# A change to a kernel

A Trainium2 kernel in raw Bass. Each change is traced through the code before it is run; then its result is given, and at the end why.

## The inputs

From the reference program:

~~~python
kernel_name = 'mk_recurrent_d2_jaxref_r4_91b905'
~~~

The reference program's inputs, by name, type and shape:

~~~text
L0_attn_x: float32 [4, 2048, 256]
L0_attn_w_qkv: float32 [768, 256]
L0_attn_w_out: float32 [256, 256]
L0_attn_b_out: float32 [256]
L0_ffn_gate_w: float32 [16, 256]
L0_ffn_We1: float32 [16, 127, 256]
L0_ffn_be1: float32 [16, 127]
L0_ffn_We3: float32 [16, 127, 256]
L0_ffn_be3: float32 [16, 127]
L0_ffn_We2: float32 [16, 255, 128]
L0_ffn_be2: float32 [16, 255]
L0_ffn_Ws1: float32 [255, 256]
L0_ffn_bs1: float32 [255]
L0_ffn_Ws3: float32 [255, 256]
L0_ffn_bs3: float32 [255]
L0_ffn_Ws2: float32 [255, 256]
L0_ffn_bs2: float32 [255]
L1_attn_W_q: float32 [256, 256]
L1_attn_W_k: float32 [256, 256]
L1_attn_W_v: float32 [256, 256]
L1_attn_W_o: float32 [256, 256]
L1_attn_gn_weight: float32 [256]
L1_attn_gn_bias: float32 [256]
L1_ffn_w_gate: float32 [704, 256]
L1_ffn_w_up: float32 [704, 256]
L1_ffn_w_down: float32 [256, 704]
~~~

## The kernel

This version passes the check below. Parts that the changes do not touch are left out, as marked.

~~~python
from contextlib import ExitStack
import numpy as np
import concourse.bass as bass
from concourse import mybir
ALU = mybir.AluOpType
ACT = mybir.ActivationFunctionType
AX = mybir.AxisListType.X
F32, F16, BF16, I32 = mybir.dt.float32, mybir.dt.float16, mybir.dt.bfloat16, mybir.dt.int32
P = 128
D = 256
C = D // P
BATCH, SEQ = 4, 2048
TOK = BATCH * SEQ
TILES = TOK // P
TB = SEQ // P
G = 4
GROUPS = TILES // G
H, DH = 16, 16
E, TOPK = 16, 2
# ... lines 20 to 22 left out
SLOT_TILES = (TOK * TOPK + E * (P - 1)) // P + 1
# ... lines 24 to 28 left out
SUB = 64
# ... lines 30 to 32 left out
Y_SCALE, ST_SCALE = 2.0 ** -4, 2.0 ** -8
WS = 64.0
EPS_LN, EPS_T, EPS_DEN, EPS_GN = 1e-5, 1e-6, 1e-6, 1e-5
LAG = 2
EXPERT_TILES = 2
EXPERT_LAG = 6
PACK = {}
# ... lines 40 to 47 left out
BIAS = {"e": (0, E * EB), "s13": (E * EB, 2 * SINTER), "s2": (E * EB + 2 * SINTER, OUTW),
# ... lines 49 to 57 left out
class Tile:
    def __init__(self, n, slot, pair, slot4=None):
        self.n, self.slot, self.pair, self.slot4 = n, slot, pair, slot4
def done4(t):
    return t.n + 5
def done(t):
    return t.n + (LAG + 1)
def prev(t):
    return t.n + LAG
def free(t):
    return t.n + 1
def landed(t):
    return 16 * t.pair + 16
def slot_free(t):
    return 16 * t.pair
def pipeline(eng, count, stages, slots=LAG):
    depth = max(skew for skew, _ in stages)
    start = depth + slots + (count - depth) % slots
    def step(i, c):
        for skew, stage in stages:
            k = c - skew
            if i is None and 0 <= k < count:
                stage(Tile(k, k % LAG, k // LAG, k % slots))
            elif i is not None:
                stage(Tile(slots * i + k, k % LAG, slots // LAG * i + k // LAG, k % slots))
    for s in range(min(start, count)):
        step(None, s)
    if count > start:
        with eng.Fori(0, (count - start) // slots) as i:
            for r in range(slots):
                step(i, start + r)
    for s in range(count, count + depth):
        step(None, s)
def unrolled(count, stages):
    depth = max(skew for skew, _ in stages)
    for s in range(count + depth):
        for skew, stage in stages:
            if 0 <= s - skew < count:
                stage(Tile(s - skew, (s - skew) % LAG, (s - skew) // LAG))
# ... lines 97 to 105 left out
    def sb(self, name, shape, dt=F32):
        return self.enter_context(self.nc.sbuf_tensor(f"{self.name}_{name}", shape, dt))
    def sem(self, name):
        self.used.append(self.nc.alloc_semaphore(name=f"{self.name}_{name}"))
        return self.used[-1]
    def sems(self, names):
        return [self.sem(n) for n in names.split()]
    def slot_sems(self, name):
        return [self.sem(f"{name}{u}") for u in range(LAG)]
def prime(eng, *sems):
    for s in sems:
        eng.sem_inc(s, LAG)
def through(eng, passed):
    eng.sem_inc(passed, 1)
def split3(pe, out, lhs, rhs, first, last):
    pairs = ((0, 0), (1, 0), (0, 1))
# ... lines 122 to 129 left out
        s_const, s_hi, s_lo, s_fill, s_after = ph.sems("const hi lo fill after")
# ... lines 131 to 161 left out
def as_float32(xT):
    return xT[:].rearrange("p t c m -> p t (c m)").bitcast(F32)
# ... lines 164 to 177 left out
        s_stats, s_mv, s_ve, s_rstd, s_xn, s_hi, s_lo, s_tr, s_ev, s_pass, s_dpass = ph.sems(
            "stats mv ve rstd xn hi lo tr ev pass dpass")
# ... lines 180 to 306 left out
def phase_norm_fp4(nc, ps, x_dram, mhalf, xT_all, xq_T):
    with Phase(nc, "normB") as ph:
# ... lines 309 to 320 left out
        s_stats, s_mv, s_ve, s_rstd, s_shift, s_xn, s_hi, s_lo, s_pass = ph.sems(
# ... lines 322 to 326 left out
        def _(sp):
            def load(t):
# ... lines 329 to 396 left out
        def _(act):
            prime(act, s_xn, s_hi)
            fq.prime_act(act)
            def normalise(t):
# ... lines 401 to 403 left out
                for k in range(G):
                    ins = act.activation(xn[:, t.slot, k], xin[:, t.slot4, k], ACT.Identity,
                                         scale=rstd[:, t.slot, k:k + 1], bias=shift[:, t.slot, k:k + 1])
# ... lines 407 to 417 left out
    def __init__(self, ph, name, width, scale, work=None, rstep=None):
        self.width, self.blocks, self.scale_out = width, width // BLK, scale
        sb = lambda n, w, dt=F32: ph.sb(f"{name}_{n}", [P, LAG, w], dt)
# ... lines 421 to 488 left out
        act.activation(out, self.shaped(t, out), ACT.Copy, scale=self.scale_out).then_inc(self.hi, 1)
# ... lines 490 to 500 left out
def phase_fp4_weights(nc, ps, w_dram, ident, GU, DN):
    gu_tiles, dn_tiles = 2 * FF // P, D // P
    gu_steps = gu_tiles * D // FF
    steps = gu_steps + dn_tiles
    with Phase(nc, "fp4w") as ph:
# ... lines 506 to 511 left out
        s_fill, s_turn, s_evac = ph.sems("fill turn evac")
# ... lines 513 to 523 left out
        def _(dve):
# ... lines 525 to 528 left out
            def scale(t):
                dve.wait_ge(s_win[t.n], 16)
                fq.dve_amax(dve, t, win[:, t.n])
                fq.dve_step(dve, t)
                fq.dve_reciprocal(dve, t)
                fq.dve_scale(dve, t, win[:, t.n])
# ... lines 535 to 556 left out
        def _(act):
# ... lines 558 to 565 left out
            for n, (dst, tiles) in enumerate(groups):
                act.wait_ge(s_turn, n + 1)
                src = banks[n % len(banks)][:, 0:len(tiles) * P]
                if n >= 2 * C:
                    src = src.rearrange("p (c m) -> p c m", m=D)
                act.activation(dst, src, ACT.Copy).then_inc(s_evac, 1)
def phase_ffn(nc, ps, xq_T, GU, DN):
    half, both = FF // 2, 2 * FF // P
    with Phase(nc, "ffn") as ph:
# ... lines 575 to 578 left out
        gate = [ps[:, 2 * k, 0:half] for k in range(2)]
# ... lines 580 to 584 left out
        s_down, s_g, s_pass = ph.sems("down g pass")
# ... lines 586 to 598 left out
        def _(pe):
            prime(pe, *s_up)
            pe.sem_inc(s_down, 4)
            def project(k):
                def stage(t):
                    x = xq_T[:, bass.ds(t.n, 1)].rearrange("p o c m -> p (o c) m")
                    pe.wait_ge(s_h[k], prev(t))
                    for n, bank in ((0, gate[k]), (1, upp[k])):
                        cols = slice(n * FF + k * half, n * FF + (k + 1) * half)
                        for c in range(C):
                            ins = split3(pe, bank, (x[:, c], x[:, C + c]), (GU[:, c, 0, cols], GU[:, c, 1, cols]),
                                         c == 0, c == C - 1)
                    ins.then_inc(s_up[k], 1)
# ... lines 612 to 621 left out
        def _(act):
            fq.prime_act(act)
            prime(act, *s_th, s_g)
            def sigmoid(k):
                def stage(t):
                    act.wait_ge(s_up[k], done(t))
                    act.wait_ge(s_h[k], free(t))
                    act.activation(th[:, t.slot, k], gate[k], ACT.Silu, scale=1 / WS).then_inc(s_th[k], 1)
# ... lines 630 to 643 left out
        def _(dve):
            fq.prime_dve(dve)
            prime(dve, *s_h)
            def swish(k):
                def stage(t):
                    u = t.slot
                    dve.wait_ge(s_th[k], done(t))
                    dve.wait_ge(fq.v, free(t))
                    dve.scalar_tensor_tensor(h[:, u, k * half:(k + 1) * half], th[:, u, k], 1 / WS, upp[k],
                                             ALU.mult, ALU.mult).then_inc(s_h[k], 1)
# ... lines 654 to 671 left out
def phase_route(nc, ps, scores, consts, w_lo, w_hi, pos_lo, pos_hi, tile_expert):
    tri, ones, rev, tile_start = consts
    with Phase(nc, "route") as ph:
        eq, cand, hot1, rest, hit, pos = (ph.sb(n, [P, TILES, E]) for n in "eq cand hot1 rest hit pos".split())
        hit16 = ph.sb("hit16", [P, TILES, E], F16)
        m1, m2, c1, c2, a, b = (ph.sb(n, [P, TILES]) for n in "m1 m2 c1 c2 a b".split())
        total, count, before = ph.sb("total", [P, E, TILES]), ph.sb("count", [P, E, TILES]), ph.sb("before", [P, E, TILES])
# ... lines 679 to 700 left out
        def _(dve):
# ... lines 702 to 750 left out
            pairs, n_pairs = te[:].rearrange("p (n k) -> p k n", k=EXPERT_TILES), SLOT_TILES // EXPERT_TILES
# ... lines 752 to 757 left out
def phase_dense(nc, ps, xT_all, w0, bias, ones2, khalf, kv_sum, pos_lo, pos_hi, tok_id, perm_dram, z_dram, e_dram, E16):
    s13, s2 = 2 * SINTER, OUTW
    ZLAG = 5
    with Phase(nc, "dense") as ph:
# ... lines 762 to 771 left out
        junk = ph.sb("junk", [P, LAG, 2, D])
        sums2, se = ph.sb("sums2", [P, LAG, 2]), ph.sb("se", [P, LAG, 2])
        ss = [sums2[:, u, 0:1] for u in range(LAG)]
# ... lines 775 to 779 left out
        s_store = ph.slot_sems("store")
# ... lines 781 to 790 left out
        def _(sp):
            sp.wait_ge(s_zfill, 2)
            sp.dma_start(perm_dram.rearrange("(p t) o -> p (t o)", p=P), zero_rows[:]).then_inc(s_clear, 16)
            def store(t):
# ... lines 795 to 855 left out
        def _(act):
            prime(act, s_vhi, s_ke, s_kr, s_th, s_khi, s_sq, s_hhi, s_zc, s_zsq)
            act.wait_ge(s_zfill, 2)
            def nonlinear(t):
# ... lines 860 to 870 left out
                act.activation(ke[:, u], kr[:, u], ACT.Exp, scale=-1.0).then_inc(s_ke, 1)
            def key_hi(t):
# ... lines 873 to 878 left out
                act.activation(junk[:, t.slot, 0, 0:SINTER], hs[t.slot][:, 1:D], ACT.Square,
                               accum_out=ss[t.slot]).then_inc(s_sq, 1)
# ... lines 881 to 884 left out
            def z_out(t):
                act.wait_ge(s_z, done(t))
                act.wait_ge(s_store[t.slot], slot_free(t))
                act.activation(zs[t.slot][:, 1:D], zp[t.slot], ACT.Copy, scale=1 / WS).then_inc(s_zc, 1)
                act.wait_ge(s_time, t.n + ZLAG + 1)
                act.wait_ge(s_zsq, free(t))
                act.activation(junk[:, t.slot, 1, 0:OUTW], zp[t.slot], ACT.Square, scale=1 / WS,
                               accum_out=ssz[t.slot]).then_inc(s_zsq, 1)
            def expert_hi(t):
                if t.slot4 == 0:
                    act.wait_ge(s_eload, 16 * (t.n // 4) + 16)
                    part = E16[:, bass.ds(t.n // 4, 1), 0, 0:EW].rearrange("p o k -> p (o k)")
                    act.activation(part, e_stage[:], ACT.Copy, scale=WS).then_inc(s_ehi, 1)
            pipeline(act, TILES, [(7, z_out), (10, expert_hi), (3, hidden_hi), (2, key_hi), (1, nonlinear)], 4)
        @block.vector
        def _(dve):
            prime(dve, s_vlo, s_kmax, s_kp, s_u, s_s, s_klo, s_hlo, s_hT)
            dve.sem_inc(s_kvadd, 1)
            dve.memset(v16[:, :, 0, :, P:P + 2], 1.0).then_inc(s_fill, 1)
            dve.memset(v16[:, :, 1, :, P:P + 2], 0.0).then_inc(s_fill, 1)
            dve.memset(kv_sum[:], 0.0).then_inc(s_fill, 1)
            dve.memset(zero_rows[:], 0.0).then_inc(s_zfill, 1)
            dve.wait_ge(s_fill, 3)
            def elementwise(t):
                u = t.slot
                dve.wait_ge(s_kr, done(t))
                dve.scalar_tensor_tensor(v16[:, u, 1, :, 0:P], kvp[u][:, D:2 * D].rearrange("p (c m) -> p c m", c=C),
                                         1 / WS, v16[:, u, 0, :, 0:P], ALU.mult, ALU.subtract).then_inc(s_vlo, 1)
# ... lines 913 to 923 left out
            def key_lo(t):
                dve.wait_ge(s_khi, done(t))
                dve.tensor_tensor(k16[:, t.slot, 1], kp[:, t.slot], k16[:, t.slot, 0], ALU.subtract).then_inc(s_klo, 1)
            def hidden_lo(t):
                dve.wait_ge(s_hhi, done(t))
                dve.tensor_tensor(hs16[:, t.slot, 1], hs[t.slot], hs16[:, t.slot, 0], ALU.subtract).then_inc(s_hlo, 1)
# ... lines 930 to 940 left out
            def expert_lo(t):
                if t.slot4 == 0:
                    dve.wait_ge(s_ehi, t.n // 4 + 1)
                    hi, lo = (E16[:, bass.ds(t.n // 4, 1), k, 0:EW].rearrange("p o k -> p (o k)") for k in range(2))
                    dve.scalar_tensor_tensor(lo, e_stage[:], WS, hi, ALU.mult, ALU.subtract).then_inc(s_elo, 1)
# ... lines 946 to 952 left out
        def _(pool):
# ... lines 954 to 956 left out
            def times(n):
# ... lines 958 to 966 left out
                pool.tensor_scalar(se[:, u], sums2[:, u], 1.0, EPS_T, ALU.add, ALU.max).then_inc(s_te, 1)
                pool.wait_ge(s_te, n + LAG + 1)
                first = 0 if n < TILES else 1
                pool.tensor_tensor(rows[:, u, first:2, 0], se[:, u, first:2], khalf[1][:, first:2], ALU.pow).then_inc(s_time, 1)
            def scatter(t):
                if t.n >= LAG:
                    pool.wait_ge(s_scat[t.slot], 2 * slot_free(t))
# ... lines 974 to 984 left out
def phase_perm(nc, ps, perm_dram, perm_T, ident32, kv_sum, kvm16, blocks, heads):
    rows = SLOT_TILES - P
    with Phase(nc, "perm") as ph:
        pr = ph.sb("pr", [P, 2, P])
        tmp = ph.sb("tmp", [P, BATCH, C, KVW])
        s_load, s_tr, s_step, s_out = ph.sems("load tr step out")
# ... lines 991 to 1018 left out
def phase_experts(nc, ps, E16, B16, ones2, ident, power, perm_T, tile_expert, x16_dram, rows_dram):
# ... lines 1020 to 1022 left out
    with Phase(nc, "experts") as ph:
# ... lines 1024 to 1031 left out
        junk = ph.sb("junk", [P, LAG, 2, U, D])
        ss, so = ph.sb("ss", [P, LAG, U]), ph.sb("so", [P, LAG, U])
        se = ph.sb("se", [P, LAG, 2, U])
        (s_pass, s_turn, s_gT, s_up, s_th, s_u, s_s, s_sq, s_te, s_time, s_hhi, s_hlo, s_turn2, s_hT, s_down,
         s_oc, s_osq, s_teo, s_one, s_spass) = ph.sems(
            "pass turn gT up th u s sq te time hhi hlo turn2 hT down oc osq teo one spass")
        s_gather, s_store = ph.slot_sems("gather"), ph.slot_sems("store")
# ... lines 1039 to 1044 left out
        def _(sp):
            by_pair = rows_dram.rearrange("(t k p) d -> t p k d", k=U, p=P)
            def store(t):
# ... lines 1048 to 1055 left out
        def _(pool):
            prime(pool, s_time)
            pool.wait_ge(s_one, 1)
            def gather(t):
                pool.wait_ge(s_gather[t.slot], U * slot_free(t))
                pool.wait_ge(s_turn, free(t))
                through(pool, s_pass)
                for k in range(U):
                    pool.indirect_dma_start(g16[:, t.slot, k], None, x16_dram,
                                            bass.IndirectOffsetOnAxis(ap=perm_T[:, t.n * U + k:t.n * U + k + 1], axis=0)
                                            ).then_inc(s_gather[t.slot], 16)
            def times(n):
# ... lines 1068 to 1075 left out
                which = slice(0 if n < count else 1, 2)
                pool.tensor_tensor(rows[:, u, which, :, 0], se[:, u, which], power[:, which], ALU.pow).then_inc(s_time, 1)
# ... lines 1078 to 1083 left out
        def _(pe):
# ... lines 1085 to 1095 left out
            def turn(t):
                pe.wait_ge(s_gather[t.slot], U * landed(t))
# ... lines 1098 to 1114 left out
            def turn2(t):
                pe.wait_ge(s_hlo, done(t))
                pe.wait_ge(s_hhi, done(t))
                pe.wait_ge(s_hT, prev(t))
# ... lines 1119 to 1135 left out
        def _(act):
            prime(act, s_th, s_sq, s_hhi, s_oc, s_osq)
            def gate(t):
                act.wait_ge(s_up, done(t))
                act.wait_ge(s_u, free(t))
                act.activation(th[:, t.slot], hp[t.slot][:, :, 0:INTER], ACT.Tanh, scale=0.5 / WS).then_inc(s_th, 1)
            def square(t):
# ... lines 1143 to 1145 left out
                for k in range(U):
                    ins = act.activation(junk[:, t.slot, 0, k, 0:INTER], hs[t.slot][:, k, 1:width], ACT.Square,
                                         accum_out=ss[:, t.slot, k:k + 1])
# ... lines 1149 to 1153 left out
            def output(t):
# ... lines 1155 to 1157 left out
                act.wait_ge(s_store[t.slot], slot_free(t))
                act.activation(os[t.slot][:, :, 1:D], op[t.slot], ACT.Copy, scale=1 / WS).then_inc(s_oc, 1)
                for k in range(U):
                    ins = act.activation(junk[:, t.slot, 1, k, 0:OUTW], op[t.slot][:, k], ACT.Square, scale=1 / WS,
                                         accum_out=so[:, t.slot, k:k + 1])
# ... lines 1163 to 1165 left out
        def _(dve):
# ... lines 1167 to 1169 left out
            def hidden_clamp(t):
                dve.wait_ge(s_sq, done(t))
                dve.wait_ge(s_time, free(t))
                dve.tensor_scalar(se[:, t.slot, 0], ss[:, t.slot], 1.0, EPS_T, ALU.add, ALU.max).then_inc(s_te, 1)
            def out_clamp(t):
                dve.wait_ge(s_osq, done(t))
                dve.wait_ge(s_time, t.n + OLAG + 1)
                dve.tensor_scalar(se[:, (t.slot + OLAG) % LAG, 1], so[:, t.slot], 1.0, EPS_T, ALU.add, ALU.max).then_inc(s_teo, 1)
# ... lines 1178 to 1189 left out
            def hidden_lo(t):
                dve.wait_ge(s_hhi, done(t))
                dve.tensor_tensor(hs16[:, t.slot, 1], hs[t.slot], hs16[:, t.slot, 0], ALU.subtract).then_inc(s_hlo, 1)
# ... lines 1193 to 1202 left out
def phase_attention(nc, ps, xT_all, w0, bias, ones2, ident, kvm16):
    U = 2
    N, count = U * P, TILES // U
    with Phase(nc, "attn") as ph:
# ... lines 1207 to 1212 left out
        (s_q, s_qn, s_qe, s_qm, s_qp, s_qhi, s_qlo, s_num, s_den, s_rden, s_o, s_ohi, s_olo, s_turn, s_oT, s_out,
         s_so) = ph.sems("q qn qe qm qp qhi qlo num den rden o ohi olo turn oT out so")
# ... lines 1215 to 1220 left out
        def _(pe):
# ... lines 1222 to 1232 left out
            def numerators(t):
                pe.wait_ge(s_qlo, done(t))
                pe.wait_ge(s_qhi, done(t))
                pe.wait_ge(s_o, prev(t))
# ... lines 1237 to 1244 left out
            def turn(t):
                pe.wait_ge(s_olo, done(t))
                pe.wait_ge(s_ohi, done(t))
                pe.wait_ge(s_oT, prev(t))
# ... lines 1249 to 1266 left out
        def _(act):
            prime(act, s_qn, s_qe, s_qhi, s_ohi, s_oT, s_so)
            def negative(t):
                act.wait_ge(s_q, done(t))
                act.wait_ge(s_qm, free(t))
                act.activation(qn[:, t.slot], qps[t.slot], ACT.Relu, scale=-1 / WS).then_inc(s_qn, 1)
                act.wait_ge(s_qn, done(t))
                act.wait_ge(s_qp, free(t))
                act.activation(qe[:, t.slot], qn[:, t.slot], ACT.Exp, scale=-1.0).then_inc(s_qe, 1)
# ... lines 1276 to 1287 left out
            def result(t):
                act.wait_ge(s_out, done(t))
                act.activation(as_float32(xT_all)[:, bass.ds(t.n * U, U)], ops[t.slot], ACT.Copy, scale=1 / WS).then_inc(s_so, 1)
            pipeline(act, count, [(9, result), (7, out_T), (5, out_hi), (1, negative), (2, query_hi)])
        @block.vector
        def _(dve):
            prime(dve, s_qm, s_qp, s_den, s_rden, s_o)
# ... lines 1295 to 1313 left out
                for k in range(U):
                    for c in range(C):
                        ins = dve.tensor_tensor(o[:, u, k, c * P:(c + 1) * P].rearrange("p (h m) -> p h m", m=DH),
                                                nps[:, k, c, 0:P].rearrange("p (h m) -> p h m", m=DH),
                                                rden[:, u, k, c].unsqueeze(2).to_broadcast([P, HB, DH]), ALU.mult)
                ins.then_inc(s_o, 1)
            pipeline(dve, count, [(4, divide), (1, query)])
        @block.gpsimd
        def _(pool):
            prime(pool, s_qlo, s_olo)
            def query_lo(t):
                pool.wait_ge(s_qhi, done(t))
                pool.wait_ge(s_num, free(t))
                pool.tensor_tensor(q16[:, t.slot, 1], qp[:, t.slot], q16[:, t.slot, 0], ALU.subtract).then_inc(s_qlo, 1)
            def out_lo(t):
                pool.wait_ge(s_ohi, done(t))
# ... lines 1330 to 1490 stand in the diff
def ago(t, back):
    return t.n + (WRAP + 1 - back)
def prime_wrap(eng, *sems):
    for s in sems:
        eng.sem_inc(s, WRAP)
def phase_retention(nc, ps, xT_all, w1, tables, ident, ystat, yT_all):
    parity, causal, kdecay, qdecay, sdecay, keep_state = tables
    DIAG, U = 2 * D + DH, 3
    with Phase(nc, "ret") as ph:
        vpad = ph.sb("vpad", [P, U, 2 * DIAG], F16)
        v16 = ph.sb("v16", [P, U, SUBS, 2, D], F16)
        kd = ph.sb("kd", [P, U, D])
        kd16 = ph.sb("kd16", [P, U, 2, D], F16)
        kx16 = ph.sb("kx16", [P, U, 2, C, SUBS, 2, SUB], F16)
        qd = ph.sb("qd", [P, U, C, P])
        q16 = ph.sb("q16", [P, U, 2, C, P], F16)
# ... lines 1507 to 1511 left out
        (s_fill, s_zero, s_kv, s_q, s_vhi, s_vlo, s_kd, s_qd, s_kdhi, s_kdlo, s_qhi, s_qlo, s_turn, s_kx, s_u, s_t0, s_r1,
         s_t1, s_r0, s_sthi, s_stlo, s_s, s_p, s_phi, s_plo, s_y, s_yev, s_stat, s_pass, s_spass) = ph.sems(
            "fill zero kv q vhi vlo kd qd kdhi kdlo qhi qlo turn kx u t0 r1 t1 r0 sthi stlo s p phi plo y yev stat pass spass")
        s_vx = [ph.sem(f"vx{n}") for n in range(U)]
# ... lines 1516 to 1518 left out
        kt, vps = ([ps[:, 4 + u, at:at + D] for u in range(U)] for at in (0, D))
# ... lines 1520 to 1523 left out
        def own_heads(u, part, e):
            at = e * DIAG + part * D
            return vpad[:, u, at:at + D].rearrange("p (g x m) -> p g x m", x=2, m=DH)[:, :, 0]
# ... lines 1527 to 1530 left out
        def _(sp):
            def spread(t):
                sp.wait_ge(s_y, ago(t, 3))
                through(sp, s_spass)
                sp.wait_ge(s_vlo, after(t))
                sp.wait_ge(s_vhi, after(t))
                for s in range(SUBS):
                    for e in range(2):
                        src = vpad[s * SUB:(s + 1) * SUB, t.slot4, e * 2 * D:(e + 1) * 2 * D]
                        dst = v16[e * SUB:(e + 1) * SUB, t.slot4, s].rearrange("p k d -> p (k d)")
                        sp.dma_start(dst, src).then_inc(s_vx[t.slot4], 16)
            pipeline(sp, TILES, [(3, spread)], 3)
        @block.tensor
        def _(pe):
            prime_wrap(pe, s_kv, s_q, s_turn, s_u, s_s, s_y)
            def scores(t):
# ... lines 1547 to 1553 left out
                for c in range(C):
                    for s in range(SUBS):
                        for n, (a, b) in enumerate(passes):
                            for r in range(4):
                                rows = slice(32 * r, 32 * r + 32)
# ... lines 1559 to 1565 left out
            def turn(t):
# ... lines 1567 to 1570 left out
                for part in range(2):
                    for c in range(C):
                        at = (part * C + c) * P
                        ins = pe.transpose(turned[:, at:at + P], kd16[:, t.slot4, part, c * P:(c + 1) * P], ident[:])
                ins.then_inc(s_turn, 1)
            def updates(t):
# ... lines 1577 to 1581 left out
                for c in range(C):
                    for n, (a, b) in enumerate(passes):
                        for r in range(4):
                            for s in range(SUBS):
                                rows = slice(s * SUB, (s + 1) * SUB)
                                at = c * P + 32 * r
# ... lines 1588 to 1643 left out
        def _(act):
            prime_wrap(act, s_vhi, s_kdhi, s_qhi, s_kx, s_phi, s_sthi, s_yev)
            act.wait_ge(s_zero, 2)
            def keep_result(t):
                act.wait_ge(s_y, after(t))
                act.activation(yT_all[:, bass.ds(t.n, 1)].rearrange("p o c m -> p (o c) m"), yps, ACT.Copy,
                               scale=1 / Y_SCALE).then_inc(s_yev, 1)
# ... lines 1651 to 1660 left out
            def keys_T(t):
                act.wait_ge(s_turn, after(t))
                act.wait_ge(s_s, ago(t, 3))
                src = turned.rearrange("p (k j) -> p k j", j=SUB)
# ... lines 1665 to 1747 left out
        def _(pool):
            prime_wrap(pool, s_kdlo, s_qlo, s_plo, s_stlo)
            def keys_lo(t):
                pool.wait_ge(s_kdhi, after(t))
                pool.tensor_tensor(kd16[:, t.slot4, 1], kd[:, t.slot4], kd16[:, t.slot4, 0],
                                   ALU.subtract).then_inc(s_kdlo, 1)
            def queries_lo(t):
                u = t.slot4
                pool.wait_ge(s_qhi, after(t))
                pool.tensor_tensor(q16[:, u, 1], qd[:, u], q16[:, u, 0], ALU.subtract).then_inc(s_qlo, 1)
# ... lines 1758 to 1763 left out
            def states_lo(t):
                u = t.slot4
                pool.wait_ge(s_sthi, after(t))
                pool.tensor_tensor(st16[:, u, 1], state[:, u], st16[:, u, 0], ALU.subtract).then_inc(s_stlo, 1)
            pipeline(pool, TILES, [(4, states_lo), (2, keys_lo), (3, queries_lo), (4, scores_lo)], 3)
def phase_group_norm(nc, ps, ystat, gn, blocks32, mhalf, affine):
    BC = BATCH * C
    with Phase(nc, "gn") as ph:
        agg = ph.sb("agg", [P, BC, 2])
        m, d, e, ve, rstd = (ph.sb(n, [P, BC]) for n in "m d e ve rstd".split())
        s_step, s_mean, s_e, s_var, s_ve, s_rstd, s_pass = ph.sems("step mean e var ve rstd pass")
# ... lines 1775 to 1808 left out
        def _(pool):
            pool.wait_ge(s_ve, 1)
            pool.tensor_tensor(rstd[:], ve[:], mhalf[:, 0:BC], ALU.pow).then_inc(s_rstd, 1)
def phase_output(nc, ps, yT_all, affine, w1, x1_dram, g1_all, out_dram):
    with Phase(nc, "out") as ph:
        y16 = ph.sb("y16", [P, LAG, 2, C, G, P], F16)
        yn = ph.sb("yn", [P, LAG, C, G, P])
        x1 = ph.sb("x1", [P, LAG, G, D])
        prod = ph.sb("prod", [P, LAG, G, D])
        s_yn, s_hi, s_lo, s_o, s_prod, s_x = ph.sems("yn hi lo o prod x")
        s_in, s_store = ph.slot_sems("in"), ph.slot_sems("store")
# ... lines 1820 to 1822 left out
        def _(sp):
            def load(t):
                sp.wait_ge(s_x, free(t))
                sp.dma_start(x1[:, t.slot], token_groups(x1_dram)[t.n]).then_inc(s_in[t.slot], 16)
            def store(t):
# ... lines 1828 to 1830 left out
            for u in range(LAG):
                sp.wait_ge(s_store[u], 16 * (GROUPS // LAG))
        @block.vector
        def _(dve):
# ... lines 1835 to 1844 left out
            def add(t):
                dve.wait_ge(s_o, done(t))
                dve.wait_ge(s_in[t.slot], landed(t))
                dve.wait_ge(s_store[t.slot], slot_free(t))
# ... lines 1849 to 1851 left out
                dve.tensor_tensor(prod[:, t.slot], prod[:, t.slot], x1[:, t.slot], ALU.add).then_inc(s_x, 1)
# ... lines 1853 to 1862 left out
        def _(pool):
            prime(pool, s_lo)
            def part_lo(t):
                pool.wait_ge(s_hi, done(t))
                pool.wait_ge(s_o, free(t))
                pool.tensor_tensor(y16[:, t.slot, 1], yn[:, t.slot], y16[:, t.slot, 0], ALU.subtract).then_inc(s_lo, 1)
            pipeline(pool, GROUPS, [(1, part_lo)])
        @block.tensor
        def _(pe):
            prime(pe, s_o)
# ... lines 1873 to 1881 left out
            pipeline(pe, GROUPS, [(1, project)])
def program(nc, a):
    scratch = lambda n, shape, dt=F32: nc.dram_tensor(n, shape, dt, kind="Internal").ap()
    x16_dram = scratch("x16_dram", [TOK, 2 * D], F16)
    perm_dram = scratch("perm_dram", [SLOT_TILES * P, 1])
    z_dram, x1_dram = (scratch(n, [TOK, D]) for n in ("z_dram", "x1_dram"))
    rows_dram = scratch("rows_dram", [SLOT_TILES * P, D])
    b_dram = scratch("b_dram", [2, 1, BIASW], F16)
    with Phase(nc, "all") as keep:
# ... lines 1891 to 1893 left out
        mhalf = keep.sb("mhalf", [P, 2 * G])
        xT_all = keep.sb("xT_all", [P, TILES, 2 * C, P], F16)
# ... lines 1896 to 1898 left out
        with Phase(nc, "moe0") as keep0:
# ... lines 1900 to 1905 left out
            w_lo, w_hi = keep0.sb("w_lo", [P, TILES]), keep0.sb("w_hi", [P, TILES])
            pos_lo, pos_hi = keep0.sb("pos_lo", [P, TILES], I32), keep0.sb("pos_hi", [P, TILES], I32)
            tile_expert = keep0.sb("tile_expert", [1, SLOT_TILES // EXPERT_TILES + EXPERT_LAG], I32)
            kv_sum = keep0.sb("kv_sum", [P, BATCH, C, P + 2])
            with Phase(nc, "l0") as l0:
                W = l0.sb("W", [P, C, 2, PACKW], F16)
                kvm16 = l0.sb("kvm16", [P, BATCH, 2, C, KVW], F16)
                perm_T = l0.sb("perm_T", [P, SLOT_TILES], I32)
                B16 = l0.sb("B16", [P, BIASW], F16)
                scores = l0.sb("scores", [P, TILES, E])
                def bias(name):
                    at, width = BIAS[name]
                    return B16[:, at:at + width]
                def w0(name, c, part, lo=0, n=None):
                    at, width = PACK[name]
                    return W[:, c, part, at + lo:at + lo + (width if n is None else n)]
# ... lines 1922 to 1925 left out
                phase_split_weights(nc, "weights0", [(dst[:], a[name]) for dst, name in constants],
                                    [(a["w_pack0"][c], W[:, c, 0], W[:, c, 1]) for c in range(C)] +
                                    [(a["b_pack"], b16[:, 0], b16[:, 1])],
                                    [(mhalf[:, 0:G], -0.5), (mhalf8[:], -0.5), (mhalf[:, G:2 * G], 0.5), (B16[:], 0.0)],
                                    [[(b_dram[part].rearrange("o (p k) -> (o p) k", p=BIAS_ROWS), b16[:, part])
                                      for part in range(2)],
                                     [(B16[32 * part:32 * part + 1, :], b_dram[part]) for part in range(2)]])
                phase_norm(nc, "normA", ps, a["x"], ident, mhalf, xT_all, x16_dram,
                           lambda c, part: w0("gate", c, part), scores)
                phase_route(nc, ps, scores, (tri, ones, rev, tile_start), w_lo, w_hi, pos_lo, pos_hi, tile_expert)
                with Phase(nc, "moe") as moe:
                    E16 = moe.sb("E16", [P, E, 2, EW + 1], F16)
                    phase_dense(nc, ps, xT_all, w0, bias, ones2, (ident, mhalf[:, G:2 * G]), kv_sum, pos_lo, pos_hi,
                                tok_id, perm_dram, z_dram, a["e_pack"], E16)
                    phase_perm(nc, ps, perm_dram, perm_T, ident32, kv_sum, kvm16, blocks, heads)
# ... lines 1941 to 1947 stand in the diff
        xq_T = l1.sb("xq_T", [P, TILES, 2 * C, P], F16)
        phase_norm_fp4(nc, ps, x1_dram, mhalf, xT_all, xq_T)
        with Phase(nc, "w1") as w1:
            GU = w1.sb("GU", [P, C, 2, 2 * FF], F16)
            DN = w1.sb("DN", [P, 2 * FF // P + FFC, D], F16)
            phase_fp4_weights(nc, ps, a["w_fp4"], ident, GU, DN)
            phase_ffn(nc, ps, xq_T, GU, DN)
        with Phase(nc, "l1b") as l1:
            yT_all = as_float32(xT_all).rearrange("p t (c m) -> p t c m", c=C)
            W1 = l1.sb("W1", [P, C, 2, PACK1W], F16)
            ystat = l1.sb("ystat", [P, C, TILES, 6])
            affine = l1.sb("affine", [P, 2, BATCH * C])
            gn = l1.sb("gn", [P, 2, C])
            def w1(name, c, part, lo=0, n=None):
                at, width = PACK1[name]
                return W1[:, c, part, at + lo:at + lo + (width if n is None else n)]
            with Phase(nc, "tables") as tb:
# ... lines 1965 to 1971 left out
                phase_split_weights(nc, "weights1", [(dst[:], a[name]) for dst, name in tables],
                                    [(a["w_pack1"][c], W1[:, c, 0], W1[:, c, 1]) for c in range(C)])
                phase_retention(nc, ps, xT_all, w1, (parity, causal, kdecay, qdecay, sdecay, keep_state), ident,
                                ystat, yT_all)
            phase_group_norm(nc, ps, ystat, gn, blocks2[:, 0:P], mhalf8, affine)
            phase_output(nc, ps, yT_all, affine, w1, x1_dram, as_float32(xq_T), a["out"])
def host_layout(i):
# ... lines 1979 to 1983 left out
    out["w_pack0"] = chunks(np.concatenate([
        T("L0_ffn_gate_w"), wqkv[D:3 * D].T, wqkv[0:D].T, T("L0_attn_w_out"),
        T("L0_ffn_Ws1"), T("L0_ffn_Ws3"), T("L0_ffn_Ws2")], axis=1))
    b = lambda n: np.asarray(i[n])
    out["b_pack"] = np.concatenate([
        np.concatenate([b("L0_ffn_be1"), b("L0_ffn_be3"), b("L0_ffn_be2")], axis=1).reshape(-1),
        b("L0_ffn_bs1"), b("L0_ffn_bs3"), b("L0_ffn_bs2"), b("L0_attn_b_out")]).reshape(BIAS_ROWS, -1)
    p, f = np.arange(P)[:, None], np.float32
    w13 = np.concatenate([b("L0_ffn_We1"), b("L0_ffn_We3")], axis=1).transpose(0, 2, 1).reshape(E, C, P, -1)
    out["e_pack"] = np.concatenate([w13[:, 0], w13[:, 1], b("L0_ffn_We2").transpose(0, 2, 1)], axis=2)
    side_by_side = lambda w: w.reshape(-1, P, w.shape[1]).transpose(1, 0, 2).reshape(P, -1)
    out["w_fp4"] = np.concatenate([side_by_side(np.concatenate([b("L1_ffn_w_gate"), b("L1_ffn_w_up")])),
                                   side_by_side(b("L1_ffn_w_down"))], axis=1)
    out["c_ident32"] = np.eye(P, dtype=f)
    out["c_blocks"] = np.tile((p // DH == p.T // DH).astype(f), (1, C))
    out["w_pack1"] = chunks(np.concatenate([T("L1_attn_W_k"), T("L1_attn_W_v"), T("L1_attn_W_q"), T("L1_attn_W_o")],
                                           axis=1))
    out["gn"] = np.stack([b("L1_attn_gn_weight").reshape(C, P).T, b("L1_attn_gn_bias").reshape(C, P).T], axis=1)
# ... lines 2002 to 2025 left out
def kernel(**inputs):
# ... lines 2027 to 2034 left out
    result = run_bass_kernel_spmd(nc, [arrays], core_ids=[0])
    return result.results[0]["out"].reshape(BATCH, SEQ, D)
~~~

## The check

Each version is built for the chip and then run in the instruction-level simulator with its race detector on. The run must end, and the outputs must be finite and agree with the reference within bounds. A version can fail by a data race, a semaphore race, a deadlock, NaN or inf, wrong values, a read of memory that it has not written, or a refusal by the build. The simulator fills memory that was never written with NaN and refuses most reads of bytes that still belong to an earlier tile.

## Change 1, to the kernel above

~~~diff
--- before.py
+++ after.py
@@ -1330,161 +1330,168 @@
                 pool.wait_ge(s_turn, free(t))
                 pool.tensor_tensor(o16[:, t.slot, 1], o[:, t.slot], o16[:, t.slot, 0], ALU.subtract).then_inc(s_olo, 1)
             pipeline(pool, count, [(5, out_lo), (2, query_lo)])
-def phase_combine(nc, x_dram, s_all, z_dram, rows_dram, w_lo, w_hi, pos_lo, pos_hi, mhalf, x1_dram):
+def phase_combine(nc, x_dram, s_all, z_dram, rows_dram, w_lo, w_hi, pos_lo, pos_hi, x1_dram):
     with Phase(nc, "combine") as ph:
         big = lambda n, slots=LAG: ph.sb(n, [P, slots, G, D])
         xin, zin, sig = (big(n) for n in "xin zin sig".split())
         oa, ob, y = (big(n, 4) for n in "oa ob y".split())
         small = lambda n: ph.sb(n, [P, LAG, 3, G])
-        head, headsq, ss, diff, norm = (small(n) for n in "head headsq ss diff norm".split())
-        wn, weight = ph.sb("wn", [P, LAG, G]), ph.sb("weight", [P, LAG, G])
-        junk = ph.sb("junk", [P, 3, G, D])
-        ib = ph.sb("ib", [P, LAG, 2, G], I32)
+        headsq, ss, diff, norm = (small(n) for n in "headsq ss diff norm".split())
+        grow, weight = ph.sb("grow", [P, LAG, G]), ph.sb("weight", [P, LAG, G])
+        junk = ph.sb("junk", [P, LAG, G, D])
+        power = ph.sb("power", [P, 3, G])
         s_in, s_ga, s_gb, s_store = (ph.slot_sems(n) for n in ("in", "ga", "gb", "store"))
-        s_ib, s_pass = ph.sems("ib pass")
-        s_ss, s_head, s_sqr, s_diff, s_max, s_norm = ([ph.sem(f"{n}{k}") for k in range(3)]
-                                                      for n in ("ss", "head", "sqr", "diff", "max", "norm"))
-        s_wn, s_weight, s_y1, s_y1t, s_y2, s_y3, s_gate, s_sg, s_x1 = ph.sems("wn weight y1 y1t y2 y3 gate sg x1")
+        s_ss = [None] + [ph.sem(f"ss{k}") for k in (1, 2)]
+        s_fill, s_grow, s_growth, s_sqr, s_diff, s_max, s_norm = ph.sems("fill grow growth sqr diff max norm")
+        s_weight, s_y1, s_y1t, s_y2, s_y3, s_gate, s_sg, s_x1 = ph.sems("weight y1 y1t y2 y3 gate sg x1")
         block = ph.enter_context(nc.Block())
         views = [token_groups(d) for d in (x_dram, z_dram, x1_dram)]
+        steps = range(GROUPS + 4)
+        def group(n):
+            return Tile(n, n % LAG, n // LAG, n % 4) if 0 <= n < GROUPS else None
+        def live(i):
+            have = [k for k in range(3) if group(i - 1 - k)]
+            return slice(have[0], have[-1] + 1) if have else None
         @block.sync
         def _(sp):
             def load(t):
-                sp.wait_ge(s_x1, t.n + 3)
+                if t.n >= LAG:
+                    sp.wait_ge(s_x1, t.n - LAG + 1)
                 for dst, src in ((xin, views[0]), (zin, views[1])):
                     sp.dma_start(dst[:, t.slot], src[t.n]).then_inc(s_in[t.slot], 16)
             def store(t):
-                sp.wait_ge(s_x1, done4(t))
+                sp.wait_ge(s_x1, t.n + 1)
                 sp.dma_start(views[2][t.n], sig[:, t.slot]).then_inc(s_store[t.slot], 16)
-            pipeline(sp, GROUPS, [(0, load), (2, store)])
+            unrolled(GROUPS, [(0, load), (2, store)])
             for u in range(LAG):
                 sp.wait_ge(s_store[u], 16 * (GROUPS // LAG))
         @block.gpsimd
         def _(pool):
-            prime(pool, s_ib, *s_norm)
+            pool.memset(power[:], -0.5).then_inc(s_fill, 1)
+            pool.wait_ge(s_fill, 1)
             def gather(t):
-                pool.wait_ge(s_ga[t.slot], G * slot_free(t))
-                pool.wait_ge(s_gb[t.slot], G * slot_free(t))
-                pool.wait_ge(s_y2, t.n + 1)
-                pool.tensor_copy(ib[:, t.slot, 0], pos_lo[:, bass.ds(t.n * G, G)])
-                pool.tensor_copy(ib[:, t.slot, 1], pos_hi[:, bass.ds(t.n * G, G)]).then_inc(s_ib, 1)
-                pool.wait_ge(s_ib, done(t))
-                through(pool, s_pass)
-                rows_of(t, 0, oa, s_ga)
-            def rows_of(t, which, dst, landed_on):
-                for k in range(G):
-                    pool.indirect_dma_start(
-                        dst[:, t.slot4, k], None, rows_dram,
-                        bass.IndirectOffsetOnAxis(ap=ib[:, t.slot, which, k:k + 1], axis=0)).then_inc(landed_on[t.slot], 16)
-            def gather_second(t):
-                rows_of(t, 1, ob, s_gb)
-            def root(k):
-                def stage(t):
-                    pool.wait_ge(s_max[k], done(t))
-                    pool.wait_ge(*((s_y2, t.n + 3), (s_y3, free(t)), (s_gate, free(t)))[k])
-                    pool.tensor_tensor(norm[:, t.slot, k], diff[:, t.slot, k], mhalf[:, 0:G], ALU.pow).then_inc(s_norm[k], 1)
-                return stage
-            pipeline(pool, GROUPS, [(0, gather), (1, root(0)), (0, gather_second), (2, root(1)), (3, root(2))], 4)
+                if t.n >= 4:
+                    pool.wait_ge(s_y2, t.n - 3)
+                for pos, dst, arrived in ((pos_lo, oa, s_ga), (pos_hi, ob, s_gb)):
+                    pool.wait_ge(arrived[t.slot], 16 * G * t.pair)
+                    for k in range(G):
+                        at = bass.IndirectOffsetOnAxis(ap=pos[:, t.n * G + k:t.n * G + k + 1], axis=0)
+                        pool.indirect_dma_start(dst[:, t.slot4, k], None, rows_dram, at).then_inc(arrived[t.slot], 16)
+            def roots(i):
+                u, which = i % LAG, live(i)
+                pool.wait_ge(s_max, i)
+                if group(i - 4):
+                    pool.wait_ge(s_y2, i - 3)
+                if group(i - 5):
+                    pool.wait_ge(s_y3, i - 4)
+                    pool.wait_ge(s_gate, i - 5)
+                pool.tensor_tensor(norm[:, u, which], diff[:, u, which], power[:, which], ALU.pow).then_inc(s_norm, 1)
+            for i in steps:
+                if group(i):
+                    gather(group(i))
+                if live(i):
+                    roots(i)
         @block.scalar
         def _(act):
-            prime(act, *s_ss, s_gate)
-            def squares(t, k, src, scale):
-                act.wait_ge(s_ss[k], prev(t))
+            def squares(t, k, i):
                 for g in range(G):
-                    kw = {} if scale is None else {"scale": scale(g)}
-                    ins = act.activation(junk[:, k, g, 1:D], src[:, t.slot4, g, 1:D], ACT.Square,
-                                         accum_out=ss[:, t.slot, k, g:g + 1], **kw)
+                    ins = act.activation(junk[:, k - 1, g, 1:D], y[:, t.slot4, g, 1:D], ACT.Square,
+                                         accum_out=ss[:, i % LAG, k, g:g + 1])
                 ins.then_inc(s_ss[k], 1)
-            def first(t):
-                act.wait_ge(s_ga[t.slot], G * landed(t))
-                act.wait_ge(s_diff[0], free(t))
-                squares(t, 0, oa, lambda g: w_lo[:, bass.ds(t.n * G + g, 1)])
-            def second(t):
-                act.wait_ge(s_y2, done4(t))
-                act.wait_ge(s_diff[1], free(t))
-                squares(t, 1, y, None)
-            def third(t):
-                act.wait_ge(s_y3, done(t))
-                act.wait_ge(s_diff[2], free(t))
-                squares(t, 2, y, None)
-            def gate(t):
-                act.wait_ge(s_norm[2], done(t))
+            def gate(t, i):
+                act.wait_ge(s_norm, i - 1)
                 act.wait_ge(s_store[t.slot], slot_free(t))
                 for g in range(G):
                     ins = act.activation(sig[:, t.slot, g], y[:, t.slot4, g], ACT.Silu,
-                                         scale=norm[:, t.slot, 2, g:g + 1])
+                                         scale=norm[:, (i - 1) % LAG, 2, g:g + 1])
                 ins.then_inc(s_gate, 1)
-            pipeline(act, GROUPS, [(1, first), (4, gate), (2, second), (3, third)], 4)
+            for i in steps:
+                if group(i - 4):
+                    gate(group(i - 4), i)
+                if i > LAG and live(i - LAG):
+                    act.wait_ge(s_diff, i - LAG)
+                if group(i - 2):
+                    act.wait_ge(s_y2, i - 1)
+                    squares(group(i - 2), 1, i)
+                if group(i - 3):
+                    act.wait_ge(s_y3, i - 2)
+                    squares(group(i - 3), 2, i)
         @block.vector
         def _(dve):
-            prime(dve, *s_head, *s_sqr, *s_diff, *s_max, s_wn, s_weight, s_y1, s_y1t, s_y3, s_sg)
-            dve.sem_inc(s_y2, 4)
-            dve.sem_inc(s_x1, 4)
-            def squared_head(t, k):
-                dve.wait_ge(s_head[k], done(t))
-                dve.tensor_tensor(headsq[:, t.slot, k], head[:, t.slot, k], head[:, t.slot, k], ALU.mult).then_inc(s_sqr[k], 1)
-            def inner(k):
-                def stage(t):
-                    u = t.slot
-                    dve.wait_ge(s_sqr[k], done(t))
-                    dve.wait_ge(s_ss[k], done(t))
-                    dve.wait_ge(s_norm[k], free(t))
-                    dve.tensor_tensor(diff[:, u, k], headsq[:, u, k], ss[:, u, k], ALU.subtract).then_inc(s_diff[k], 1)
-                    dve.wait_ge(s_diff[k], done(t))
-                    dve.tensor_scalar(diff[:, u, k], diff[:, u, k], EPS_T, None, ALU.max).then_inc(s_max[k], 1)
-                return stage
-            def first(t):
-                u = t.slot
-                dve.wait_ge(s_ga[u], G * landed(t))
-                dve.tensor_tensor(wn[:, u], oa[:, t.slot4, :, 0], w_lo[:, bass.ds(t.n * G, G)], ALU.mult).then_inc(s_wn, 1)
-                dve.wait_ge(s_wn, done(t))
-                dve.tensor_scalar(head[:, u, 0], wn[:, u], 1.0, None, ALU.add).then_inc(s_head[0], 1)
-                squared_head(t, 0)
-            def second(t):
+            def first(t, i):
+                u = i % LAG
+                w = w_lo[:, t.n * G:(t.n + 1) * G]
+                dve.wait_ge(s_ga[t.slot], G * landed(t))
+                dve.scalar_tensor_tensor(grow[:, u], oa[:, t.slot4, :, 0], 2.0, w, ALU.mult, ALU.add).then_inc(s_grow, 1)
+                dve.wait_ge(s_grow, t.n + 1)
+                if i > LAG:
+                    dve.wait_ge(s_norm, i - LAG)
+                dve.tensor_tensor(headsq[:, u, 0], grow[:, u], w, ALU.mult).then_inc(s_growth, 1)
+                dve.wait_ge(s_growth, t.n + 1)
+                dve.tensor_scalar(diff[:, u, 0], headsq[:, u, 0], 1.0, EPS_T, ALU.add, ALU.max)
+            def second(t, i):
                 u, v = t.slot, t.slot4
-                dve.wait_ge(s_norm[0], done(t))
-                dve.tensor_tensor(weight[:, u], norm[:, u, 0], w_lo[:, bass.ds(t.n * G, G)], ALU.mult).then_inc(s_weight, 1)
-                dve.wait_ge(s_weight, done(t))
-                dve.wait_ge(s_x1, t.n + 1)
+                dve.wait_ge(s_norm, i - 1)
+                first_norm = norm[:, (i - 1) % LAG, 0]
+                dve.tensor_tensor(weight[:, u], first_norm, w_lo[:, t.n * G:(t.n + 1) * G], ALU.mult).then_inc(s_weight, 1)
+                dve.wait_ge(s_weight, t.n + 1)
+                if t.n >= 4:
+                    dve.wait_ge(s_gate, t.n - 3)
                 for g in range(G):
                     ins = dve.tensor_scalar(y[:, v, g], oa[:, v, g], weight[:, u, g:g + 1], None, ALU.mult)
                 ins.then_inc(s_y1, 1)
-                dve.wait_ge(s_y1, done(t))
-                dve.tensor_tensor(y[:, v, :, 0], y[:, v, :, 0], norm[:, u, 0], ALU.add).then_inc(s_y1t, 1)
-                dve.wait_ge(s_y1t, done(t))
+                dve.wait_ge(s_y1, t.n + 1)
+                dve.tensor_tensor(y[:, v, :, 0], y[:, v, :, 0], first_norm, ALU.add).then_inc(s_y1t, 1)
+                dve.wait_ge(s_y1t, t.n + 1)
                 dve.wait_ge(s_gb[u], G * landed(t))
                 for g in range(G):
-                    ins = dve.scalar_tensor_tensor(y[:, v, g], ob[:, v, g], w_hi[:, bass.ds(t.n * G + g, 1)],
+                    ins = dve.scalar_tensor_tensor(y[:, v, g], ob[:, v, g], w_hi[:, t.n * G + g:t.n * G + g + 1],
                                                    y[:, v, g], ALU.mult, ALU.add)
                 ins.then_inc(s_y2, 1)
-                dve.wait_ge(s_y2, done4(t))
-                dve.tensor_copy(head[:, u, 1], y[:, v, :, 0]).then_inc(s_head[1], 1)
-                squared_head(t, 1)
-            def third(t):
+            def third(t, i):
                 u, v = t.slot, t.slot4
-                dve.wait_ge(s_norm[1], done(t))
-                dve.wait_ge(s_ss[1], done(t))
+                dve.wait_ge(s_norm, i - 1)
+                dve.wait_ge(s_ss[1], t.n + 1)
                 dve.wait_ge(s_in[u], 2 * landed(t))
                 for g in range(G):
-                    ins = dve.scalar_tensor_tensor(y[:, v, g], y[:, v, g], norm[:, u, 1, g:g + 1], zin[:, u, g],
+                    ins = dve.scalar_tensor_tensor(y[:, v, g], y[:, v, g], norm[:, (i - 1) % LAG, 1, g:g + 1], zin[:, u, g],
                                                    ALU.mult, ALU.add)
                 ins.then_inc(s_y3, 1)
-                dve.wait_ge(s_y3, done(t))
-                dve.tensor_copy(head[:, u, 2], y[:, v, :, 0]).then_inc(s_head[2], 1)
-                squared_head(t, 2)
             def result(t):
-                u, v = t.slot, t.slot4
-                dve.wait_ge(s_gate, done(t))
-                dve.tensor_tensor(sig[:, u], s_all[:, bass.ds(t.n * G, G)], sig[:, u], ALU.mult).then_inc(s_sg, 1)
-                dve.wait_ge(s_sg, done(t))
+                u = t.slot
+                dve.wait_ge(s_gate, t.n + 1)
+                dve.tensor_tensor(sig[:, u], s_all[:, t.n * G:(t.n + 1) * G], sig[:, u], ALU.mult).then_inc(s_sg, 1)
+                dve.wait_ge(s_sg, t.n + 1)
                 dve.tensor_tensor(sig[:, u], sig[:, u], xin[:, u], ALU.add).then_inc(s_x1, 1)
-            pipeline(dve, GROUPS, [(1, first),
-                                  (2, second),
-                                  (3, third),
-                                  (1, inner(0)),
-                                  (4, result),
-                                  (2, inner(1)),
-                                  (3, inner(2))], 4)
+            def inner(i):
+                u, made = i % LAG, 0
+                pairs = [(k, group(i - 1 - k)) for k in (1, 2) if group(i - 1 - k)]
+                for k, t in pairs:
+                    dve.wait_ge((s_y2, s_y3)[k - 1], t.n + 1)
+                    time = y[:, t.slot4, :, 0]
+                    ins = dve.tensor_tensor(headsq[:, u, k], time, time, ALU.mult)
+                which = slice(pairs[0][0], pairs[-1][0] + 1)
+                ins.then_inc(s_sqr, 1)
+                dve.wait_ge(s_sqr, i - 1)
+                for k, t in pairs:
+                    dve.wait_ge(s_ss[k], t.n + 1)
+                dve.tensor_tensor(diff[:, u, which], headsq[:, u, which], ss[:, u, which], ALU.subtract).then_inc(s_diff, 1)
+                dve.wait_ge(s_diff, i)
+                dve.tensor_scalar(diff[:, u, which], diff[:, u, which], EPS_T, None, ALU.max).then_inc(s_max, 1)
+            for i in steps:
+                if group(i - 2):
+                    second(group(i - 2), i)
+                if group(i - 3):
+                    third(group(i - 3), i)
+                if group(i - 1):
+                    first(group(i - 1), i)
+                if group(i - 4):
+                    result(group(i - 4))
+                if i == 1:
+                    dve.sem_inc(s_diff, 1)
+                    dve.sem_inc(s_max, 1)
+                if group(i - 2) or group(i - 3):
+                    inner(i)
 WRAP = 8
 def after(t):
     return t.n + (WRAP + 1)
@@ -1941,7 +1948,7 @@
                     phase_experts(nc, ps, E16, B16, ones2, ident, mhalf[:, G:2 * G].rearrange("p (k u) -> p k u", k=2), perm_T,
                                   tile_expert, x16_dram, rows_dram)
                 phase_attention(nc, ps, xT_all, w0, bias, ones2, ident, kvm16)
-            phase_combine(nc, a["x"], as_float32(xT_all), z_dram, rows_dram, w_lo, w_hi, pos_lo, pos_hi, mhalf, x1_dram)
+            phase_combine(nc, a["x"], as_float32(xT_all), z_dram, rows_dram, w_lo, w_hi, pos_lo, pos_hi, x1_dram)
         layer1(nc, a, ps, ident, mhalf, mhalf8, blocks2, xT_all, x1_dram)
 def layer1(nc, a, ps, ident, mhalf, mhalf8, blocks2, xT_all, x1_dram):
     with Phase(nc, "l1") as l1:
~~~

### Trace

1. The hunks, in order.
 - Signature and call: `mhalf` leaves `phase_combine`; both ends change alike.
 - Buffers: `head`, `wn`, `ib` go; `grow` and `power` [P,3,G] come; `junk` shrinks from 3 to LAG=2 blocks.
 - Semaphores: `s_fill, s_grow, s_growth` are new; `s_sqr, s_diff, s_max, s_norm` become single; the primes, `s_ib`, `s_pass`, `s_head`, `s_wn` go.
 - `steps = range(GROUPS + 4)` is 0..19 (GROUPS = 64/4 = 16); `group`, `live` are new.
 - Sync: unrolled loads and stores. Pool: gathers index straight from `pos_lo`/`pos_hi`; one `pow` per step covers up to three roots.
 - Scalar: the squares of `oa` go; two squares and the gate stay.
 - Vector: `first` uses a closed form; `inner` is joined; at `i == 1` two bare `sem_inc`.

2. `live(i)`: i=0 None; i=1 is 0:1; i=2 is 0:2; i=3..16 is 0:3; i=17 is 1:3; i=18 is 2:3; i=19 None. Pool runs `roots` for 1..18, so `s_norm` is i after step i. `inner` runs for 2..18, and with the +1 at i=1 `s_diff` and `s_max` both stand at i after step i. `s_sqr` starts at i=2, so `wait_ge(s_sqr, i - 1)` fits. No count is off.

3. Does the closed form keep the value? Before: (1 + w·a0)² − w²|a|². With a0² = 1 + |a|² (the experts phase forms its time as `pow` of `1 + so`), this is 1 + 2w·a0 + w². Now: `grow` = 2·a0 + w, times w, plus 1. These are equal, if the omitted line stores that time in column 0, as `oa[:, ..., 0]` suggests.

4. Are slots consistent? At step i, `inner` reads `ss[:, i%2, k]` for group i-1-k; `squares` writes `ss[:, i % LAG, k]` for groups i-2 (k=1) and i-3 (k=2). They agree. Consumers at step i read `norm[(i-1)%2]`, row 0 for group i-2, row 1 for i-3, row 2 for i-4: exactly what `roots(i-1)` made.

5. Can `roots(i)` overwrite `norm[i%2]` while step i-1 consumers still read it? The printed waits look one short: the gate at step i-1 is group i-5 and needs `s_gate` at i-4, while Pool waits for i-5. But `roots` first has `pool.wait_ge(s_max, i)`, which follows DVE's `result(group(i-4))` with `dve.wait_ge(s_gate, t.n + 1)`, that is i-3. DVE's own readers of step i-1 also precede; `inner(i-1)` waited `s_y3` for group i-4, and `second` waited its own `s_y1t`. Closed by the `s_max` wait.

6. Is `ss` or `junk` reused too early? For `ss`, step i waits `s_diff` ≥ i-2, after which `inner(i-2)` has read the slot. The old `s_ss` self-wait guarding `junk` is gone; step i+1 waits `s_y2` ≥ i, produced by `second` at DVE step i+1, after `inner(i)` waited `s_ss[1]`. The same path covers k=2 through `s_y3`. Closed.

7. Reuse of `y` (4 slots): `second(t)` for t ≥ 4 waits `s_gate` ≥ t-3, the gate of t-4, the last reader. `third` rewrites `y` in place after `s_ss[1]` ≥ t+1. `oa`/`ob`: `gather(n)` waits `s_y2` ≥ n-3, `second(n-4)` finished; the Scalar read of `oa` no longer exists. `sig`: the gate waits `s_store` ≥ 16·pair. `xin`/`zin`: `load(n)` waits `s_x1` ≥ n-1, `result(n-2)`. All close.

8. DMA counts: a group adds 4·16 to `s_ga[slot]`, and `G * landed(t)` = 64(pair+1); the next gather on that slot waits 64·pair, so two batches never share a partial count. `s_in` takes 32 per load and `2 * landed(t)` asks all of it; the next load on the slot follows `s_x1`. `pos_lo` is I32, as an index column like `perm_T` in the experts phase.

9. Deadlock? At step 4: DVE `second(2)` needs `s_norm` 3, Pool `roots(3)` needs `s_max` 3, from DVE step 3. Scalar `gate(0)` needs `s_norm` 3; DVE `result(0)` needs that gate. Step 19: `gate(15)` needs `s_norm` 18, reached; Scalar's `s_diff` 17 is reached. Pool's `gather(4)` needs `s_y2` 1, from DVE step 2, fed by `roots(1)`. No cycle. `power` is filled by `memset` with `s_fill` awaited before use. Operands are all SBUF; Pool touches no PSUM. Space falls.

10. Who orders `diff[:, u, 0]` with its reader? `first` ends with `dve.tensor_scalar(diff[:, u, 0], headsq[:, u, 0], 1.0, EPS_T, ALU.add, ALU.max)`, with no `then_inc`. Pool's `roots(i)` reads `diff[:, u, which]` after `s_max` ≥ i. For i ≥ 2 the later `inner(i)` carries `.then_inc(s_max, 1)` on an engine instruction behind that write in DVE's strict FIFO, after waits for two intermediate results. That orders it for i=2..16.

11. At i=1 `inner` does not run. The DVE stream is: `grow`, wait, `headsq`, wait `s_growth` 1, `tensor_scalar` into `diff[:, 1, 0]`, then `dve.sem_inc(s_diff, 1)` and `dve.sem_inc(s_max, 1)`. Pool has `wait_ge(s_max, 1)` and then reads `diff[:, 1, 0:1]`. Is the bare increment a completion signal? The Trainium skill (PSUM page) says a semaphore operation on its own is run by the sequencer, which waits only until earlier instructions are dispatched, and that the increment belongs on the producing instruction, or on a drain. So `s_max` can reach 1 while the `tensor_scalar` is in flight. No engine instruction stands between them, and no wait on that result.

12. Could another wait of Pool cover it? At i=1 `group(-3)` and `group(-4)` are None, so the `s_y2`, `s_y3` and `s_gate` waits are absent. `gather(1)` before it only issues DMAs. Nothing remains. Other bare `sem_inc` uses visible here are `prime`, before any compute, and `through`, after waits; neither publishes data. `diff` row 0 of slot 1 has not been written before, so a read that came early would also meet NaN or another phase's bytes; the unordered access itself is met first.

13. The `s_diff` increment at i=1 publishes nothing: `ss` slot 1 was not read then. As counts, the one bare increment of `s_diff` and of `s_max` comes from DVE before every attached one, so no wait can be met by a wrong one.

14. Forecast: the one access without an ordering line is Pool's read of `diff[:, 1, 0]` in `roots(1)` against DVE's write in `first(0)`. Everything else closes, chiefly through the `s_max` wait. A data race is expected; the remaining doubt is whether the simulator lets a bare `sem_inc` stand for completion of the preceding DVE instruction, in which case the version passes.

Verdict before the run: it fails with a data race (chance of passing: 36 in 100).

### Result

The version failed with a data race.

~~~text
RaceCondition: Single-core race (core 0)
READ(combine_diff) without proper synchronization with prior op WRITE(combine_diff) which is DVE instruction #1670, but this READ is only synchronized with DVE instructions through #1669.
Prior Instruction I-11223 : DVE TensorScalarPtr wait:S[combine_growth]>=1 out=[dt.float32@combine_diff_set+12:[[24, 128], [1, 4]]] in=[dt.float32@combine_headsq_set+12:[[24, 128], [1, 4]], 1, 0.000001] op0=AluOpType.add reverse0=False op1=AluOpType.max reverse1=False apply_transpose=False is_tensor_scalar_addr=False is_scalar_tensor_tensor=False is_tensor_tensor_scan=False negate_second_output=False 
Current Instruction I-10487 :  PL TensorTensor wait:S[combine_max]>=1 out=[dt.float32@combine_norm_set+12:[[24, 128], [1, 4]]] in=[dt.float32@combine_diff_set+12:[[24, 128], [1, 4]], dt.float32@combine_power_set:[[12, 128], [1, 4]]] op=AluOpType.pow  update:S[combine_norm]++1
~~~

## Trying a fix

Steps 10 to 12 found this fault. DVE #1670 is step 11's `tensor_scalar` into `diff[:, 1, 0]` (`combine_diff_set+12`), which waits for `combine_growth`; the PL `pow` waits only for `combine_max` 1, raised by the bare `dve.sem_inc(s_max, 1)`, hence synchronisation through #1669.

~~~diff
--- before.py
+++ after.py
@@ -1429,5 +1429,7 @@
                 dve.tensor_tensor(headsq[:, u, 0], grow[:, u], w, ALU.mult).then_inc(s_growth, 1)
                 dve.wait_ge(s_growth, t.n + 1)
-                dve.tensor_scalar(diff[:, u, 0], headsq[:, u, 0], 1.0, EPS_T, ALU.add, ALU.max)
+                ins = dve.tensor_scalar(diff[:, u, 0], headsq[:, u, 0], 1.0, EPS_T, ALU.add, ALU.max)
+                if i == 1:
+                    ins.then_inc(s_max, 1)
             def second(t, i):
                 u, v = t.slot, t.slot4
@@ -1490,5 +1492,4 @@
                 if i == 1:
                     dve.sem_inc(s_diff, 1)
-                    dve.sem_inc(s_max, 1)
                 if group(i - 2) or group(i - 3):
                     inner(i)
~~~

At i = 1 the write to `diff` itself now raises `s_max`, so `roots(1)` starts after it completes. The count stays i after step i, since the bare increment goes and `inner(i)` supplies every later one. The bare `s_diff` increment only fills a count and publishes no data. No space is added. What remains is a second fault hidden by the first, such as a later buffer reuse that relies on a transitive wait, or the closed form's value. Chance of passing: 87 in 100.

The patched version passed the check.

The passing run confirms the cause: with the `s_max` increment moved onto the `tensor_scalar` at `i == 1`, the race is gone and no second fault shows, though the patched version was not run on a chip. The patch cures the fault and gives up no overlap or part of the change. The bare `s_diff` increment stays and publishes no data. The closed form stayed within the check's bounds.

## Why change 1 failed

The Trainium skill's PSUM page gives the rule: an increment that the sequencer runs on its own waits only until earlier engine instructions are dispatched, so it can fire while the producing one is in flight. Before the change, `inner(0)` ended each group's `tensor_scalar` into `diff` with `.then_inc(s_max[k], 1)`, and Pool waited for that increment before its `pow`.

A chip is exposed too by that page: Pool could take the root of stale bytes for group 0. No chip run shows it.

The trace in hindsight. Steps 10 to 12 decided it; steps 10 and 11 hold, and so does the conclusion of step 12, though not its list. Step 6 also holds on recount: `second(i-1)` runs at step i+1 and gives `s_y2` = i, and for k=2 `third(i-2)` at step i+1 gives `s_y3` = i-1, also after `inner(i)`. Step 12's list of the other bare increments is too short: `prime_wrap`, `pe.sem_inc(s_down, 4)` and `dve.sem_inc(s_kvadd, 1)` are printed as well, but they too are initial counts given before any compute, so its conclusion stands. Step 3 rested on left-out lines for column 0; the passing run of the patched version, which keeps the closed form, supports it. The doubt in step 14, whether the checker accepts a bare `sem_inc` as completion of a preceding instruction that its engine has neither waited for nor drained, is settled: it does not.

To carry over. Wherever a standalone `sem_inc` releases a reader, as it does here in place of a missing early producer, check whether that reader depends on a preceding write whose completion neither the reader nor the engine giving the increment has waited for.
